# Mix-stage semaphores given a starting count: the shared loop helper, and every wait on the mix semaphores in the Pool, Activation, DVE and PE streams

A Trainium2 kernel in raw Bass, reviewed for correctness before it was run.

## The reference

~~~python
import numpy as np
import jax
import jax.numpy as jnp
def _softmax(x, axis=-1):
    return jax.nn.softmax(x, axis=axis)
def _gelu(x):
    return jax.nn.gelu(x, approximate=True)
def _silu(x):
    return jax.nn.silu(x)
def _sigmoid(x):
    return jax.nn.sigmoid(x)
def _layernorm(x, axis=-1, eps=1e-05):
    m = jnp.mean(x, axis=axis, keepdims=True)
    v = jnp.var(x, axis=axis, keepdims=True)
    return (x - m) / jnp.sqrt(v + eps)
def _scatter_add(tgt, idx, src, axis=0):
    return tgt.at[idx].add(src)
def _segment_sum(src, seg, n):
    return jax.ops.segment_sum(src, seg, n)
kernel_name = 'mk_adj_preln_d2_adj_r2_f375cf'
def setup_inputs(seed: int=0):
    np.random.seed(seed)
    _w = jnp.asarray
    def _rec_inputs():
        import jax
        import jax.numpy as jnp
        _gk = jax.random.key(seed)
        x = -0.0002928 + 1 * jax.random.normal(jax.random.fold_in(_gk, 1), (32, 256, 64), jnp.float32)
        _a = jax.random.bernoulli(jax.random.fold_in(_gk, 2), 0.0078125, (256, 256))
        _a = jnp.logical_or(_a, jnp.swapaxes(_a, -1, -2))
        _a = jnp.logical_or(_a, jnp.eye(256, dtype=bool))
        _af = _a.astype(jnp.float32)
        _af = _af * jax.random.uniform(jax.random.fold_in(_gk, 3), (256, 256), jnp.float32, 0.05, 0.000488281)
        adj = _af
        return (x, adj)
    x, adj = _rec_inputs()
    def _L0_gnn_setup():
        import jax, jax.numpy as jnp
        import numpy as np
        B, N, IN_SIZE, K, OUT = (32, 1024, 64, 2, 64)
        NUM_MATRICES = 2 * K + 1
        key = jax.random.key(seed)
        k1, k2, k3, k4 = jax.random.split(key, 4)
        inputs_and_state = jax.random.normal(k1, (B, N, IN_SIZE), dtype=jnp.float32)
        support0 = jax.random.uniform(k2, (N, N), dtype=jnp.float32) / N
        support1 = jax.random.uniform(k3, (N, N), dtype=jnp.float32) / N
        fan_in, fan_out = (IN_SIZE * NUM_MATRICES, OUT)
        std = 1.414 * np.sqrt(2.0 / (fan_in + fan_out))
        weight = jax.random.normal(k4, (fan_in, fan_out), dtype=jnp.float32) * std
        bias = jnp.zeros((OUT,), dtype=jnp.float32)
        return {'inputs_and_state': inputs_and_state, 'support0': support0, 'support1': support1, 'weight': weight, 'bias': bias}
    _L0_gnn_all = _L0_gnn_setup()
    _L0_gnn_in = {k: v for k, v in _L0_gnn_all.items() if k in ('weight', 'bias')}
    del _L0_gnn_all
    def _L1_gnn_setup():
        import jax, jax.numpy as jnp
        import numpy as np
        NEG_INF = -1e+16
        def gat_layer(x, graph, W, b):
            h = x @ W
            s = jnp.einsum('bnd,bmd->bnm', h, h) * graph
            s = jnp.where(s == 0.0, NEG_INF, s)
            a = jax.nn.softmax(s, axis=2)
            return jnp.einsum('bnm,bmd->bnd', a, h) + b
        key = jax.random.key(seed)
        k1, k2, k3, k4, k5, k6 = jax.random.split(key, 6)
        B, N, C_IN, HID, HEADS, C_OUT = (16, 512, 64, 128, 8, 64)
        flow_x = jax.random.normal(k1, (B, N, C_IN), dtype=jnp.float32)
        graph = jax.random.randint(k2, (N, N), 0, 2).astype(jnp.float32)
        Wh = jax.random.normal(k3, (HEADS, C_IN, HID), dtype=jnp.float32)
        bh = jax.random.normal(k4, (HEADS, HID), dtype=jnp.float32)
        W_out = jax.random.normal(k5, (HID * HEADS, C_OUT), dtype=jnp.float32)
        b_out = jax.random.normal(k6, (C_OUT,), dtype=jnp.float32)
        return {'flow_x': flow_x, 'graph': graph, 'Wh': Wh, 'bh': bh, 'W_out': W_out, 'b_out': b_out}
    _L1_gnn_all = _L1_gnn_setup()
    _L1_gnn_in = {k: v for k, v in _L1_gnn_all.items() if k in ('Wh', 'bh', 'W_out', 'b_out')}
    del _L1_gnn_all
    return {'x': x, 'adj': adj, 'L0_gnn_weight': _L0_gnn_in['weight'], 'L0_gnn_bias': _L0_gnn_in['bias'], 'L1_gnn_Wh': _L1_gnn_in['Wh'], 'L1_gnn_bh': _L1_gnn_in['bh'], 'L1_gnn_W_out': _L1_gnn_in['W_out'], 'L1_gnn_b_out': _L1_gnn_in['b_out']}
def reference(x, adj, L0_gnn_weight, L0_gnn_bias, L1_gnn_Wh, L1_gnn_bh, L1_gnn_W_out, L1_gnn_b_out):
    import jax
    import jax.numpy as jnp
    def _L0_gnn_ref(inputs_and_state, support0, support1, weight, bias):
        import jax, jax.numpy as jnp
        import numpy as np
        B, N, IN_SIZE, K, OUT = (32, 1024, 64, 2, 64)
        NUM_MATRICES = 2 * K + 1
        x0 = inputs_and_state
        x_stack = [x0]
        for support in (support0, support1):
            x1 = jnp.einsum('ij,bjk->bik', support, x0)
            x_stack.append(x1)
            x_prev, x_curr = (x0, x1)
            for _ in range(2, K + 1):
                x2 = 2.0 * jnp.einsum('ij,bjk->bik', support, x_curr) - x_prev
                x_stack.append(x2)
                x_prev, x_curr = (x_curr, x2)
        x_cat = jnp.concatenate(x_stack, axis=-1)
        out = jnp.einsum('bnf,fo->bno', x_cat, weight) + bias
        return out
    def _L1_gnn_ref(flow_x, graph, Wh, bh, W_out, b_out):
        import jax, jax.numpy as jnp
        import numpy as np
        NEG_INF = -1e+16
        def gat_layer(x, graph, W, b):
            h = x @ W
            s = jnp.einsum('bnd,bmd->bnm', h, h) * graph
            s = jnp.where(s == 0.0, NEG_INF, s)
            a = jax.nn.softmax(s, axis=2)
            return jnp.einsum('bnm,bmd->bnd', a, h) + b
        heads = jax.vmap(lambda W, b: gat_layer(flow_x, graph, W, b))(Wh, bh)
        H, B, N, D = heads.shape
        cat = jnp.moveaxis(heads, 0, 2).reshape(B, N, H * D)
        x = jax.nn.leaky_relu(cat, negative_slope=0.01)
        out = gat_layer(x, graph, W_out, b_out)
        return jax.nn.leaky_relu(out, negative_slope=0.01)
    h = jnp.maximum(_layernorm(x, axis=-1), 0.0)
    x = x + _L0_gnn_ref(h, adj, adj, L0_gnn_weight, L0_gnn_bias)
    h = jnp.maximum(_layernorm(x, axis=-1), 0.0)
    x = x + _L1_gnn_ref(h, adj, L1_gnn_Wh, L1_gnn_bh, L1_gnn_W_out, L1_gnn_b_out)
    return x
_drawn_inputs = setup_inputs
def setup_inputs(seed=0):
    import zlib
    import numpy as np
    out = dict(_drawn_inputs(seed))
    spreads = {'L0_gnn_bias': (0.0, 0.1)}
    factors = {'L1_gnn_b_out': 6.597}
    for name, (base, spread) in spreads.items():
        noise = np.random.default_rng([zlib.crc32(name.encode()), seed]).standard_normal(out[name].shape)
        drawn = base * np.exp(spread * noise) if base else spread * noise
        out[name] = jnp.asarray(drawn.astype(out[name].dtype))
    for name, factor in factors.items():
        out[name] = (out[name] * factor).astype(out[name].dtype)
    return out
~~~

## The kernel before

This version passed the check below.

~~~python
import concourse.bass as bass
from concourse import mybir
from contextlib import ExitStack
P = 128
NEG_INF = 1e16
SLOPE = 0.01
EPS = 1e-5
MIX = "mix"
SLOTS = [0, 1, 2, 3, 4, MIX, 5, 6, 7]
LAG_ST, LAG_AV, LAG_CT, LAG_WO = 2, 3, 4, 5
def graph_block(nc, x, adj, l0_w, l0_b, wh, bh, w_out, b_out, out):
    F32 = mybir.dt.float32
    ALU = mybir.AluOpType
    ACT = mybir.ActivationFunctionType
    AX = mybir.AxisListType
    B, N, K = x.shape
    HEADS, _, D = wh.shape
    T = N // P
    NM = l0_w.shape[0] // K
    CB = 8
    CHUNKS = B // CB
    PAIRS = CB // 2
    BK = CB * K
    ctx = ExitStack()
    with ctx:
        def sb(name, shape, dt=F32):
            return ctx.enter_context(nc.sbuf_tensor(name, shape, dt))
        def sem(name):
            return ctx.enter_context(nc.semaphore(name))
        bank = [ctx.enter_context(nc.psum_tensor(f"bank{i}", [P, 512], F32)) for i in range(8)]
        ident = sb("ident", [P, P])
        adj_raw = sb("adj_raw", [P, T, N])
        neg_adj = sb("neg_adj", [P, T, N])
        adj_t = sb("adj_t", [P, T, N])
        l0_raw = sb("l0_raw", [P, NM, K])
        l0_sum = sb("l0_sum", [P, K])
        conv_w = sb("conv_w", [P, 3, P])
        l0_bias = sb("l0_bias", [P, K])
        head_w = sb("head_w", [K, HEADS, D])
        head_b = sb("head_b", [P, HEADS, D])
        out_w = sb("out_w", [P, HEADS, K])
        out_b = sb("out_b", [P, K])
        eps = sb("eps", [P, 1])
        xs = sb("xs", [P, B, T, K])
        xb = sb("xb", [P, 2, CB, T, K])
        hn = sb("hn", [P, 2, T, CB, K])
        sq = sb("sq", [P, T, CB, K])
        ln_sum = sb("ln_sum", [P, CB * T])
        ln_mean = sb("ln_mean", [P, CB * T])
        ln_var = sb("ln_var", [P, CB * T])
        ln_std = sb("ln_std", [P, CB * T])
        ln_rs = sb("ln_rs", [P, CB * T])
        pair_t = sb("pair_t", [P, PAIRS, N])
        conv_c = sb("conv_c", [P, T, BK])
        conv_d = sb("conv_d", [P, T, BK])
        x_t = sb("x_t", [K, B, N])
        ht = sb("ht", [D, 2, N])
        hv = sb("hv", [P, 4, T, D + 1])
        u = sb("u", [P, 2, T, N])
        msk = sb("msk", [P, 2, T, N])
        nv = sb("nv", [P, 2, T, N])
        nmax = sb("nmax", [P, 2, T])
        dd = sb("dd", [P, 2, T, N])
        pt = sb("pt", [P, 2, T, N])
        rs = sb("rs", [P, 2, T])
        cat = sb("cat", [P, 2, T, D])
        catl = sb("catl", [P, 2, T, D])
        cat_t = sb("cat_t", [D, 2, N])
        m_ht = sb("m_ht", [K, N])
        m_hv = sb("m_hv", [P, T, K + 1])
        m_u = sb("m_u", [P, T, N])
        m_msk = sb("m_msk", [P, T, N])
        m_nv = sb("m_nv", [P, T, N])
        m_nmax = sb("m_nmax", [P, T])
        m_dd = sb("m_dd", [P, T, N])
        m_pt = sb("m_pt", [P, T, N])
        m_rs = sb("m_rs", [P, T])
        m_o = sb("m_o", [P, T, K])
        m_l = sb("m_l", [P, T, K])
        HT, HV, SC, ST, AV, CT, WO = bank[0], bank[1], bank[2], bank[3], bank[4], bank[5], bank[6]
        s_ld_x = [sem(f"x_loaded{c}") for c in range(CHUNKS)]
        s_ld_adj = sem("adj_loaded")
        s_ld_w = sem("weights_loaded")
        s_ident0 = sem("ident_zeroed")
        s_const = sem("constants_ready")
        s_w_mix = sem("conv_weights_steps")
        s_negadj = sem("neg_adj_ready")
        s_adj_tp = sem("adj_transposed")
        s_adj_t = sem("adj_t_in_sbuf")
        s_ln = sem("layernorm_step_vector")
        s_ln_m = sem("layernorm_mean")
        s_ln_sq = sem("layernorm_squares")
        s_ln_std = sem("layernorm_std")
        s_hn = sem("layernorm_ready")
        s_xb = sem("residual_with_bias")
        s_pt = sem("pairs_transposed")
        s_pt_sb = sem("pairs_in_sbuf")
        s_cm = sem("conv_matmuls")
        s_cm_sb = sem("conv_in_sbuf")
        s_x1 = sem("x1_ready")
        s_xt = sem("graphs_transposed")
        s_xt_sb = sem("graphs_t_in_sbuf")
        h_ht = sem("head_proj_done")
        h_ht_sb = sem("head_ht_in_sbuf")
        h_tr = sem("head_values_transposed")
        h_hv = sem("head_values_in_sbuf")
        h_sc = sem("head_scores_done")
        h_u = sem("head_scores_weighted")
        h_msk = sem("head_mask_done")
        h_nv = sem("head_masked_max_done")
        h_dd = sem("head_shifted_scores")
        h_st = sem("head_shifted_transposed")
        h_pt = sem("head_exp_done")
        h_av = sem("head_applied")
        h_rs = sem("head_reciprocal")
        h_cat = sem("head_normalised")
        h_lk = sem("head_leaky")
        h_ct = sem("head_cat_transposed")
        h_ct_sb = sem("head_cat_t_in_sbuf")
        h_wo = sem("head_projected_out")
        m_ht_sb = sem("mix_ht_in_sbuf")
        m_tr = sem("mix_values_transposed")
        m_hv_s = sem("mix_values_in_sbuf")
        m_sc = sem("mix_scores_done")
        m_us = sem("mix_scores_weighted")
        m_mk = sem("mix_mask_done")
        m_nvs = sem("mix_masked_max_done")
        m_dds = sem("mix_shifted_scores")
        m_st = sem("mix_shifted_transposed")
        m_pts = sem("mix_exp_done")
        m_av = sem("mix_applied")
        m_rss = sem("mix_reciprocal")
        m_os_first = sem("mix_output_read_out")
        m_os = sem("mix_output_steps")
        m_y = sem("mix_output_ready")
        s_out = sem("outputs_stored")
        s_apart = sem("apart")
        def slot(b, p, lag):
            q = p - lag
            g = b
            if q < 0:
                q += len(SLOTS)
                g = b - 1
            if SLOTS[q] == MIX:
                g = g - 1
            if type(g) is int and not 0 <= g < B:
                return None
            return SLOTS[q], g
        def heads(h, g):
            return g * HEADS + (h + 1)
        def rounds(eng, body):
            body(0)
            with nc.Fori(1, B, engines=[eng]) as b:
                body(b)
            body(B)
        def apart(eng):
            eng.sem_inc(s_apart, 1)
        block = ctx.enter_context(nc.Block())
        @block.sync
        def _(sp):
            xv = x.rearrange("b (p t) k -> p b (t k)", t=T)
            xd = xs[:, :, :, :].rearrange("p b t k -> p b (t k)")
            sp.dma_start(adj_raw[:, :, :], adj.rearrange("(p t) m -> p t m", t=T)).then_inc(s_ld_adj, 16)
            for c in range(CHUNKS):
                sp.dma_start(xd[:, c * CB:(c + 1) * CB, :], xv[:, c * CB:(c + 1) * CB, :]).then_inc(s_ld_x[c], 16)
            ov = out.rearrange("b (p t) k -> p b (t k)", t=T)
            def store(g):
                sp.wait_ge(m_y, g + 1)
                sp.dma_start(ov[:, bass.ds(g, 1), :], xd[:, bass.ds(g, 1), :]).then_inc(s_out, 16)
            with nc.Fori(0, B, engines=[mybir.EngineType.SP]) as g:
                store(g)
            sp.wait_ge(s_out, 16 * B)
        @block.gpsimd
        def _(pool):
            lw = l0_w.rearrange("(m k) o -> k m o", k=K)
            for r in range(2):
                pool.dma_start(l0_raw[r * K:(r + 1) * K, :, :], lw).then_inc(s_ld_w, 16)
            pool.dma_start(l0_bias[:, :], l0_b.partition_broadcast(P)).then_inc(s_ld_w, 16)
            pool.dma_start(head_w[:, :, :], wh.rearrange("h k d -> k h d")).then_inc(s_ld_w, 16)
            pool.dma_start(head_b[:, :, :], bh.partition_broadcast(P)).then_inc(s_ld_w, 16)
            pool.dma_start(out_w[:, :, :], w_out.rearrange("(h d) o -> d h o", d=D)).then_inc(s_ld_w, 16)
            pool.dma_start(out_b[:, :], b_out.partition_broadcast(P)).then_inc(s_ld_w, 16)
            pool.memset(ident[:, :], 0.0).then_inc(s_ident0, 1)
            pool.memset(conv_w[:, :, :], 0.0).then_inc(s_const, 1)
            pool.memset(eps[:, :], EPS).then_inc(s_const, 1)
            pool.memset(hv[:, :, :, D:D + 1], 1.0).then_inc(s_const, 1)
            pool.memset(m_hv[:, :, K:K + 1], 1.0).then_inc(s_const, 1)
            pool.wait_ge(s_ident0, 1)
            pool.affine_select(out=ident[:, :], in_=ident[:, :], compare_op=ALU.not_equal, fill=1.0,
                               base=0, pattern=[[-1, P]], channel_multiplier=1).then_inc(s_const, 1)
            pool.wait_ge(s_ld_w, 7 * 16)
            for c in range(CHUNKS):
                pool.wait_ge(s_ld_x[c], 16)
                if c >= 2:
                    pool.wait_ge(s_x1, T * (c - 1))
                pool.tensor_tensor(xb[:, c % 2, :, :, :].rearrange("p b t k -> p (b t) k"),
                                   xs[:, c * CB:(c + 1) * CB, :, :].rearrange("p b t k -> p (b t) k"),
                                   l0_bias[:, :].unsqueeze(1).broadcast_to([P, CB * T, K]),
                                   ALU.add).then_inc(s_xb, 1)
            def shift(b):
                for p in range(len(SLOTS)):
                    now = slot(b, p, 0)
                    if now is None:
                        continue
                    h, g = now
                    if h == MIX:
                        pool.wait_ge(m_nvs, g + 1)
                        apart(pool)
                        for t in range(T):
                            last = pool.tensor_scalar(m_dd[:, t, :], m_nv[:, t, :], -1.0, m_nmax[:, t:t + 1],
                                                      ALU.mult, ALU.add)
                        last.then_inc(m_dds, 1)
                        continue
                    pool.wait_ge(h_nv, heads(h, g))
                    if not (type(g) is int and heads(h, g) <= 2):
                        pool.wait_ge(h_st, heads(h, g) - 2)
                    apart(pool)
                    for t in range(T):
                        last = pool.tensor_scalar(dd[:, h % 2, t, :], nv[:, h % 2, t, :], -1.0,
                                                  nmax[:, h % 2, t:t + 1], ALU.mult, ALU.add)
                    last.then_inc(h_dd, 1)
            rounds(mybir.EngineType.Pool, shift)
        @block.scalar
        def _(act):
            def ln_act(n):
                act.wait_ge(s_ln, 4 * n + 2)
                act.activation(sq[:, :, :, :], hn[:, n % 2, :, :, :], ACT.Square).then_inc(s_ln_sq, 1)
                act.wait_ge(s_ln, 4 * n + 3)
                act.activation(ln_std[:, :], ln_var[:, :], ACT.Sqrt, scale=1.0 / K, bias=eps[:, :]).then_inc(s_ln_std, 1)
            def adj_copy():
                act.wait_ge(s_adj_tp, 1)
                act.activation(adj_t[:, :, :].rearrange("p t n -> p (t n)"), bank[0][:, :], ACT.Copy).then_inc(s_adj_t, 1)
            def conv_act(c):
                for i in range(2):
                    act.wait_ge(s_pt, 2 * c + i + 1)
                    if c >= 1 and i == 0:
                        act.wait_ge(s_cm, 3 * T * c)
                    act.activation(pair_t[:, 2 * i:2 * i + 2, :].rearrange("p a n -> p (a n)"), bank[i][:, :],
                                   ACT.Copy).then_inc(s_pt_sb, 1)
                for t in range(T):
                    act.wait_ge(s_cm, 3 * T * c + t + 1)
                    act.activation(conv_c[:, t, :], bank[2 + t][:, :], ACT.Copy).then_inc(s_cm_sb, 1)
                for t in range(T):
                    act.wait_ge(s_cm, 3 * T * c + T + t + 1)
                    act.activation(conv_d[:, t, :], bank[4 + t][:, :], ACT.Copy).then_inc(s_cm_sb, 1)
            act.wait_ge(s_const, 5)
            adj_copy()
            ln_act(0)
            ln_act(1)
            for c in range(CHUNKS):
                conv_act(c)
                if c + 2 < CHUNKS:
                    ln_act(c + 2)
            ln_act(CHUNKS)
            ln_act(CHUNKS + 1)
            for i in range(B // 2):
                act.wait_ge(s_xt, i + 1)
                act.activation(x_t[:, 2 * i:2 * i + 2, :].rearrange("k b n -> k (b n)"), bank[i % 2][0:K, :],
                               ACT.Copy).then_inc(s_xt_sb, 1)
                if i % PAIRS == PAIRS - 1 and i // PAIRS + 2 < CHUNKS:
                    ln_act(CHUNKS + i // PAIRS + 2)
            def attend(b):
                for p in range(len(SLOTS)):
                    now, st, av, ct = (slot(b, p, k) for k in (0, LAG_ST, LAG_AV, LAG_CT))
                    if now is not None and now[0] == MIX:
                        act.wait_ge(h_wo, heads(HEADS - 1, now[1]))
                        act.activation(m_ht[:, :], WO[0:K, 0:N], ACT.Copy).then_inc(m_ht_sb, 1)
                    elif now is not None:
                        h, g = now
                        act.wait_ge(h_ht, heads(h, g))
                        if not (type(g) is int and heads(h, g) <= 2):
                            act.wait_ge(h_sc, heads(h, g) - 2)
                        act.activation(ht[:, h % 2, :], HT[:, 0:N], ACT.Copy).then_inc(h_ht_sb, 1)
                    if st is not None:
                        h, g = st
                        if h == MIX:
                            act.wait_ge(m_st, g + 1)
                            act.activation(m_pt[:, :, :].rearrange("p t n -> p (t n)"), ST[:, :], ACT.Exp).then_inc(m_pts, 1)
                        else:
                            act.wait_ge(h_st, heads(h, g))
                            if not (type(g) is int and heads(h, g) <= 2):
                                act.wait_ge(h_av, heads(h, g) - 2)
                            act.activation(pt[:, h % 2, :, :].rearrange("p t n -> p (t n)"), ST[:, :], ACT.Exp)\
                               .then_inc(h_pt, 1)
                    if av is not None and av[0] != MIX:
                        h, g = av
                        act.wait_ge(h_rs, heads(h, g))
                        if not (type(g) is int and heads(h, g) <= 2):
                            act.wait_ge(h_lk, heads(h, g) - 2)
                        for t in range(T):
                            last = act.activation(cat[:, h % 2, t, :], AV[:, t * (D + 1):t * (D + 1) + D], ACT.Copy,
                                                  scale=rs[:, h % 2, t:t + 1])
                        last.then_inc(h_cat, 1)
                    if ct is not None and ct[0] != MIX:
                        h, g = ct
                        act.wait_ge(h_ct, heads(h, g))
                        if not (type(g) is int and heads(h, g) <= 2):
                            act.wait_ge(h_wo, heads(h, g) - 2)
                        act.activation(cat_t[:, h % 2, :], CT[:, 0:N], ACT.Copy).then_inc(h_ct_sb, 1)
            rounds(mybir.EngineType.Activation, attend)
        @block.vector
        def _(dve):
            dve.wait_ge(s_ld_w, 7 * 16)
            dve.wait_ge(s_const, 5)
            dve.tensor_tensor(l0_sum[:, :], l0_raw[:, 2, :], l0_raw[:, 4, :], ALU.add).then_inc(s_w_mix, 1)
            dve.wait_ge(s_w_mix, 1)
            for r in range(2):
                q = slice(r * K, (r + 1) * K)
                dve.tensor_tensor(conv_w[q, 0, q], l0_raw[q, 0, :], l0_sum[q, :], ALU.subtract)
                dve.tensor_tensor(conv_w[q, 1, q], l0_raw[q, 1, :], l0_raw[q, 3, :], ALU.add)
                dve.tensor_scalar(conv_w[q, 2, q], l0_sum[q, :], 2.0, None, ALU.mult).then_inc(s_w_mix, 1)
            dve.wait_ge(s_ld_adj, 16)
            for t in range(T):
                last = dve.tensor_scalar(neg_adj[:, t, :].rearrange("p (s q) -> p s q", s=T),
                                         adj_raw[:, t, :].rearrange("p (q s) -> p s q", s=T), -1.0, None, ALU.mult)
            last.then_inc(s_negadj, 1)
            def layernorm(n, c):
                src = xs[:, c * CB:(c + 1) * CB, :, :].rearrange("p b t k -> p t b k")
                dst = hn[:, n % 2, :, :, :].rearrange("p t b k -> p (t b) k")
                sqv = sq[:, :, :, :].rearrange("p t b k -> p (t b) k")
                def wide(a):
                    return a[:, :].unsqueeze(2).broadcast_to([P, CB * T, K])
                dve.tensor_reduce(ln_sum[:, :].rearrange("p (t b) -> p t b", t=T), src, AX.X, ALU.add).then_inc(s_ln, 1)
                dve.wait_ge(s_ln, 4 * n + 1)
                dve.tensor_scalar(ln_mean[:, :], ln_sum[:, :], 1.0 / K, None, ALU.mult).then_inc(s_ln_m, 1)
                dve.wait_ge(s_ln_m, n + 1)
                dve.tensor_tensor(hn[:, n % 2, :, :, :], src,
                                  wide(ln_mean).rearrange("p (t b) k -> p t b k", t=T), ALU.subtract).then_inc(s_ln, 1)
                dve.wait_ge(s_ln_sq, n + 1)
                dve.tensor_reduce(ln_var[:, :], sqv, AX.X, ALU.add).then_inc(s_ln, 1)
                dve.wait_ge(s_ln_std, n + 1)
                dve.reciprocal(ln_rs[:, :], ln_std[:, :]).then_inc(s_ln, 1)
                dve.wait_ge(s_ln, 4 * n + 4)
                dve.scalar_tensor_tensor(dst, dst, 0.0, wide(ln_rs), ALU.max, ALU.mult).then_inc(s_hn, 1)
            def first_norm(c):
                dve.wait_ge(s_ld_x[c], 16)
                if c >= 2:
                    dve.wait_ge(s_pt, 2 * (c - 1))
                layernorm(c, c)
            first_norm(0)
            first_norm(1)
            for c in range(CHUNKS):
                for t in range(T):
                    dve.wait_ge(s_cm, 3 * T * c + 2 * T + t + 1)
                    dve.wait_ge(s_xb, c + 1)
                    dve.tensor_tensor(xs[:, c * CB:(c + 1) * CB, t, :],
                                      bank[6 + t][:, :].rearrange("p (b k) -> p b k", b=CB),
                                      xb[:, c % 2, :, t, :], ALU.add).then_inc(s_x1, 1)
                if c + 2 < CHUNKS:
                    first_norm(c + 2)
            for c in range(CHUNKS):
                dve.wait_ge(s_x1, T * (c + 1))
                if c >= 2:
                    dve.wait_ge(s_xt, PAIRS * (c - 1))
                layernorm(CHUNKS + c, c)
            def weigh(scores, u_, msk_, nv_, nmax_, s_u, s_m, s_n, count):
                dve.tensor_tensor(u_, scores, neg_adj[:, :, :].rearrange("p t n -> p (t n)"), ALU.mult).then_inc(s_u, 1)
                dve.wait_ge(s_u, count)
                dve.tensor_scalar(msk_, u_, 0.0, NEG_INF, ALU.is_equal, ALU.mult).then_inc(s_m, 1)
                dve.wait_ge(s_m, count)
                apart(dve)
                for t in range(T):
                    q = slice(t * N, (t + 1) * N)
                    last = dve.tensor_tensor_reduce(nv_[:, q], msk_[:, q], u_[:, q], 1.0, 3e38, ALU.add, ALU.min,
                                                    nmax_[:, t:t + 1])
                last.then_inc(s_n, 1)
            def attend(b):
                for p in range(len(SLOTS)):
                    now, av = (slot(b, p, k) for k in (0, LAG_AV))
                    if av is not None:
                        h, g = av
                        if h == MIX:
                            dve.wait_ge(m_av, g + 1)
                            dve.reciprocal(m_rs[:, :], AV[:, K:T * (K + 1):K + 1]).then_inc(m_rss, 1)
                            dve.wait_ge(m_rss, g + 1)
                            for t in range(T):
                                last = dve.scalar_tensor_tensor(m_o[:, t, :], AV[:, t * (K + 1):t * (K + 1) + K],
                                                                m_rs[:, t:t + 1], out_b[:, :], ALU.mult, ALU.add)
                            last.then_inc(m_os_first, 1)
                            dve.wait_ge(m_os_first, g + 1)
                            dve.scalar_tensor_tensor(m_l[:, :, :], m_o[:, :, :], SLOPE, m_o[:, :, :],
                                                     ALU.mult, ALU.max).then_inc(m_os, 1)
                            dve.wait_ge(m_os, g + 1)
                            here = xs[:, bass.ds(g, 1), :, :].rearrange("p b t k -> p (b t) k")
                            dve.tensor_tensor(here, m_l[:, :, :], here, ALU.add).then_inc(m_y, 1)
                        else:
                            dve.wait_ge(h_av, heads(h, g))
                            if not (type(g) is int and heads(h, g) <= 2):
                                dve.wait_ge(h_cat, heads(h, g) - 2)
                            dve.reciprocal(rs[:, h % 2, :], AV[:, D:T * (D + 1):D + 1]).then_inc(h_rs, 1)
                    if now is not None:
                        h, g = now
                        if h == MIX:
                            dve.wait_ge(m_tr, g + 1)
                            dve.tensor_copy(m_hv[:, :, 0:K], HV[:, 0:T * K].rearrange("p (t k) -> p t k", t=T)).then_inc(m_hv_s, 1)
                        else:
                            dve.wait_ge(h_tr, heads(h, g))
                            if not (type(g) is int and heads(h, g) <= 4):
                                dve.wait_ge(h_av, heads(h, g) - 4)
                            dve.tensor_tensor(hv[:, h % 4, :, 0:D], HV[:, 0:T * D].rearrange("p (t d) -> p t d", t=T),
                                              head_b[:, h, :].unsqueeze(1).broadcast_to([P, T, D]),
                                              ALU.add).then_inc(h_hv, 1)
                    if av is not None and av[0] != MIX:
                        h, g = av
                        dve.wait_ge(h_cat, heads(h, g))
                        if not (type(g) is int and heads(h, g) <= 2):
                            dve.wait_ge(h_ct, heads(h, g) - 2)
                        dve.scalar_tensor_tensor(catl[:, h % 2, :, :], cat[:, h % 2, :, :], SLOPE, cat[:, h % 2, :, :],
                                                 ALU.mult, ALU.max).then_inc(h_lk, 1)
                    if now is not None:
                        h, g = now
                        if h == MIX:
                            dve.wait_ge(m_sc, g + 1)
                            if type(g) is not int or g >= 1:
                                dve.wait_ge(m_dds, g)
                            flat = [a[:, :, :].rearrange("p t n -> p (t n)") for a in (m_u, m_msk, m_nv)]
                            weigh(SC[:, :], *flat, m_nmax, m_us, m_mk, m_nvs, g + 1)
                        else:
                            dve.wait_ge(h_sc, heads(h, g))
                            if not (type(g) is int and heads(h, g) <= 2):
                                dve.wait_ge(h_dd, heads(h, g) - 2)
                            flat = [a[:, h % 2, :, :].rearrange("p t n -> p (t n)") for a in (u, msk, nv)]
                            weigh(SC[:, :], *flat, nmax[:, h % 2, :], h_u, h_msk, h_nv, heads(h, g))
            rounds(mybir.EngineType.DVE, attend)
        @block.tensor
        def _(pe):
            pe.wait_ge(s_const, 5)
            pe.wait_ge(s_ld_adj, 16)
            for s in range(T):
                for t in range(T):
                    last = pe.transpose(bank[0][:, s * N + t * P:s * N + (t + 1) * P],
                                        adj_raw[:, t, s:N:T], ident[:, :])
            last.then_inc(s_adj_tp, 1)
            def conv(c):
                pe.wait_ge(s_hn, c + 1)
                for i in range(2):
                    if c == 0 and i == 0:
                        pe.wait_ge(s_adj_t, 1)
                    if c >= 1:
                        pe.wait_ge(s_pt_sb, 2 * (c - 1) + i + 1)
                    for a in range(2):
                        for t in range(T):
                            g = 2 * (2 * i + a)
                            last = pe.transpose(bank[i][:, a * N + t * P:a * N + (t + 1) * P],
                                                hn[:, c % 2, t, g:g + 2, :].rearrange("p b k -> p (b k)"), ident[:, :])
                    last.then_inc(s_pt, 1)
                for step, (source, w) in enumerate([(None, 2), (conv_c, 1), (conv_d, 0)]):
                    for t in range(T):
                        out_bank = bank[2 + 2 * step + t]
                        if step < 2 and c >= 1:
                            pe.wait_ge(s_cm_sb, 2 * T * (c - 1) + T * step + t + 1)
                        if step == 2 and c >= 1:
                            pe.wait_ge(s_x1, T * (c - 1) + t + 1)
                        if source is not None:
                            pe.wait_ge(s_cm_sb, 2 * T * c + T * step)
                            for m in range(T):
                                pe.matmul(out_bank[:, :], adj_t[:, m, t * P:(t + 1) * P], source[:, m, :],
                                          start=(m == 0), stop=False, skip_group_check=True)
                        for a in range(PAIRS):
                            if step == 0:
                                pe.wait_ge(s_pt_sb, 2 * c + a // 2 + 1)
                            if step == 0 and c == 0:
                                pe.wait_ge(s_w_mix, 3)
                            last = pe.matmul(out_bank[:, a * P:(a + 1) * P], pair_t[:, a, t * P:(t + 1) * P],
                                             conv_w[:, w, :], start=(source is None and a == 0),
                                             stop=(a == PAIRS - 1), skip_group_check=True)
                        last.then_inc(s_cm, 1)
            for c in range(CHUNKS):
                conv(c)
            for i in range(B // 2):
                c = i // PAIRS
                pe.wait_ge(s_hn, CHUNKS + c + 1)
                if i >= 2:
                    pe.wait_ge(s_xt_sb, i - 1)
                for a in range(2):
                    for t in range(T):
                        g = 2 * (i % PAIRS) + a
                        last = pe.transpose(bank[i % 2][0:K, a * N + t * P:a * N + (t + 1) * P],
                                            hn[:, (CHUNKS + c) % 2, t, g, :], ident[:, :])
                last.then_inc(s_xt, 1)
            pe.wait_ge(s_xt_sb, B // 2)
            pe.wait_ge(s_negadj, 1)
            def free(b, p, lag, s_head, s_mix):
                for back in (lag + 1, lag + 2):
                    user = slot(b, p, back)
                    if user is not None and user[0] == MIX:
                        pe.wait_ge(s_mix, user[1] + 1)
                    elif user is not None:
                        pe.wait_ge(s_head, heads(*user))
                        return
            def attend(b):
                for p in range(len(SLOTS)):
                    now, st, av, ct, wo = (slot(b, p, k) for k in (0, LAG_ST, LAG_AV, LAG_CT, LAG_WO))
                    if now is not None and now[0] != MIX:
                        h, g = now
                        if not (type(g) is int and heads(h, g) <= 1):
                            pe.wait_ge(h_ht_sb, heads(h, g) - 1)
                        apart(pe)
                        pe.matmul(HT[:, 0:N], head_w[:, h, :],
                                  x_t[:, bass.ds(g, 1), :].rearrange("k b n -> k (b n)"),
                                  start=True, stop=True).then_inc(h_ht, 1)
                    if st is not None:
                        h, g = st
                        mix = h == MIX
                        pe.wait_ge(m_dds if mix else h_dd, g + 1 if mix else heads(h, g))
                        free(b, p, LAG_ST, h_pt, m_pts)
                        src = m_dd if mix else dd[:, h % 2, :, :]
                        for s in range(T):
                            for t in range(T):
                                last = pe.transpose(ST[:, s * N + t * P:s * N + (t + 1) * P],
                                                    src[:, t, s * P:(s + 1) * P], ident[:, :])
                        last.then_inc(m_st if mix else h_st, 1)
                    if av is not None:
                        h, g = av
                        mix = h == MIX
                        w = (K if mix else D) + 1
                        pe.wait_ge(m_pts if mix else h_pt, g + 1 if mix else heads(h, g))
                        pe.wait_ge(m_hv_s if mix else h_hv, g + 1 if mix else heads(h, g))
                        free(b, p, LAG_AV, h_cat, m_os_first)
                        prob = m_pt if mix else pt[:, h % 2, :, :]
                        val = m_hv if mix else hv[:, h % 4, :, :]
                        for t in range(T):
                            for s in range(T):
                                last = pe.matmul(AV[:, t * w:(t + 1) * w], prob[:, s, t * P:(t + 1) * P],
                                                 val[:, s, :], start=(s == 0), stop=(s == T - 1))
                        last.then_inc(m_av if mix else h_av, 1)
                    if now is not None:
                        h, g = now
                        mix = h == MIX
                        w = K if mix else D
                        src = m_ht[:, :] if mix else ht[:, h % 2, :]
                        pe.wait_ge(m_ht_sb if mix else h_ht_sb, g + 1 if mix else heads(h, g))
                        free(b, p, 0, h_hv, m_hv_s)
                        apart(pe)
                        for t in range(T):
                            last = pe.transpose(HV[:, t * w:(t + 1) * w], src[:, t * P:(t + 1) * P], ident[0:w, 0:w])
                        last.then_inc(m_tr if mix else h_tr, 1)
                        free(b, p, 0, h_u, m_us)
                        for t in range(T):
                            last = pe.matmul(SC[:, t * N:(t + 1) * N], src[:, t * P:(t + 1) * P], src,
                                             start=True, stop=True)
                        last.then_inc(m_sc if mix else h_sc, 1)
                    if ct is not None and ct[0] != MIX:
                        h, g = ct
                        pe.wait_ge(h_lk, heads(h, g))
                        if not (type(g) is int and heads(h, g) <= 1):
                            pe.wait_ge(h_ct_sb, heads(h, g) - 1)
                        for t in range(T):
                            last = pe.transpose(CT[:, t * P:(t + 1) * P], catl[:, h % 2, t, :], ident[:, :])
                        last.then_inc(h_ct, 1)
                    if wo is not None and wo[0] != MIX:
                        h, g = wo
                        pe.wait_ge(h_ct_sb, heads(h, g))
                        if h == 0 and (type(g) is not int or g >= 1):
                            pe.wait_ge(m_ht_sb, g)
                        pe.matmul(WO[0:K, 0:N], out_w[:, h, :], cat_t[:, h % 2, :],
                                  start=(h == 0), stop=(h == HEADS - 1), skip_group_check=True).then_inc(h_wo, 1)
            rounds(mybir.EngineType.PE, attend)
_INS = ["x", "adj", "L0_gnn_weight", "L0_gnn_bias", "L1_gnn_Wh", "L1_gnn_bh", "L1_gnn_W_out", "L1_gnn_b_out"]
_OUTS = [((32, 256, 64), "float32")]
def kernel(**inputs):
    import numpy as _np
    import concourse.bacc as _bacc
    from concourse import mybir as _mybir
    from concourse.bass_utils import run_bass_kernel_spmd as _run
    nc = _bacc.Bacc("TRN2", target_bir_lowering=False, num_devices=1)
    arrays, args = {}, []
    for name in _INS:
        a = _np.ascontiguousarray(inputs[name])
        arrays[f"in_{name}_dram"] = a
        args.append(nc.dram_tensor(f"in_{name}_dram", a.shape, _mybir.dt.from_np(a.dtype), kind="ExternalInput").ap())
    for i, (shape, dtype) in enumerate(_OUTS):
        dt = _mybir.dt.from_np(_np.dtype(dtype))
        args.append(nc.dram_tensor(f"out_{i}_dram", shape, dt, kind="ExternalOutput").ap())
    graph_block(nc, *args)
    r = _run(nc, [arrays], core_ids=[0])
    got = tuple(r.results[0][f"out_{i}_dram"] for i in range(len(_OUTS)))
    return got[0]
~~~

## The change

Each semaphore of the mix stage except `m_y` now starts at one: the engine that produces it adds one just before its first round. The value after graph g is therefore `mixes(g)`, which is `g + 2`. Waits on the previous graph become `mixes(g) - 1` and stay positive in the first round, so the guards for the first graph disappear and no wait in the loop asks for zero. Data flow, buffers and arithmetic are meant to stay as they were.

~~~diff
--- before.py
+++ after.py
@@ -147,11 +147,15 @@
                 return None
             return SLOTS[q], g
         def heads(h, g):
             return g * HEADS + (h + 1)
-        def rounds(eng, body):
+        def mixes(g):
+            return g + 2
+        def rounds(eng, engine, body, mix_sems):
+            for s in mix_sems:
+                eng.sem_inc(s, 1)
             body(0)
-            with nc.Fori(1, B, engines=[eng]) as b:
+            with nc.Fori(1, B, engines=[engine]) as b:
                 body(b)
             body(B)
         def apart(eng):
             eng.sem_inc(s_apart, 1)
@@ -203,9 +207,9 @@
                     if now is None:
                         continue
                     h, g = now
                     if h == MIX:
-                        pool.wait_ge(m_nvs, g + 1)
+                        pool.wait_ge(m_nvs, mixes(g))
                         apart(pool)
                         for t in range(T):
                             last = pool.tensor_scalar(m_dd[:, t, :], m_nv[:, t, :], -1.0, m_nmax[:, t:t + 1],
                                                       ALU.mult, ALU.add)
@@ -218,9 +222,9 @@
                     for t in range(T):
                         last = pool.tensor_scalar(dd[:, h % 2, t, :], nv[:, h % 2, t, :], -1.0,
                                                   nmax[:, h % 2, t:t + 1], ALU.mult, ALU.add)
                     last.then_inc(h_dd, 1)
-            rounds(mybir.EngineType.Pool, shift)
+            rounds(pool, mybir.EngineType.Pool, shift, [m_dds])
         @block.scalar
         def _(act):
             def ln_act(n):
                 act.wait_ge(s_ln, 4 * n + 2)
@@ -273,9 +277,9 @@
                         act.activation(ht[:, h % 2, :], HT[:, 0:N], ACT.Copy).then_inc(h_ht_sb, 1)
                     if st is not None:
                         h, g = st
                         if h == MIX:
-                            act.wait_ge(m_st, g + 1)
+                            act.wait_ge(m_st, mixes(g))
                             act.activation(m_pt[:, :, :].rearrange("p t n -> p (t n)"), ST[:, :], ACT.Exp).then_inc(m_pts, 1)
                         else:
                             act.wait_ge(h_st, heads(h, g))
                             if not (type(g) is int and heads(h, g) <= 2):
@@ -296,9 +300,9 @@
                         act.wait_ge(h_ct, heads(h, g))
                         if not (type(g) is int and heads(h, g) <= 2):
                             act.wait_ge(h_wo, heads(h, g) - 2)
                         act.activation(cat_t[:, h % 2, :], CT[:, 0:N], ACT.Copy).then_inc(h_ct_sb, 1)
-            rounds(mybir.EngineType.Activation, attend)
+            rounds(act, mybir.EngineType.Activation, attend, [m_ht_sb, m_pts])
         @block.vector
         def _(dve):
             dve.wait_ge(s_ld_w, 7 * 16)
             dve.wait_ge(s_const, 5)
@@ -369,19 +373,19 @@
                     now, av = (slot(b, p, k) for k in (0, LAG_AV))
                     if av is not None:
                         h, g = av
                         if h == MIX:
-                            dve.wait_ge(m_av, g + 1)
+                            dve.wait_ge(m_av, mixes(g))
                             dve.reciprocal(m_rs[:, :], AV[:, K:T * (K + 1):K + 1]).then_inc(m_rss, 1)
-                            dve.wait_ge(m_rss, g + 1)
+                            dve.wait_ge(m_rss, mixes(g))
                             for t in range(T):
                                 last = dve.scalar_tensor_tensor(m_o[:, t, :], AV[:, t * (K + 1):t * (K + 1) + K],
                                                                 m_rs[:, t:t + 1], out_b[:, :], ALU.mult, ALU.add)
                             last.then_inc(m_os_first, 1)
-                            dve.wait_ge(m_os_first, g + 1)
+                            dve.wait_ge(m_os_first, mixes(g))
                             dve.scalar_tensor_tensor(m_l[:, :, :], m_o[:, :, :], SLOPE, m_o[:, :, :],
                                                      ALU.mult, ALU.max).then_inc(m_os, 1)
-                            dve.wait_ge(m_os, g + 1)
+                            dve.wait_ge(m_os, mixes(g))
                             here = xs[:, bass.ds(g, 1), :, :].rearrange("p b t k -> p (b t) k")
                             dve.tensor_tensor(here, m_l[:, :, :], here, ALU.add).then_inc(m_y, 1)
                         else:
                             dve.wait_ge(h_av, heads(h, g))
@@ -390,9 +394,9 @@
                             dve.reciprocal(rs[:, h % 2, :], AV[:, D:T * (D + 1):D + 1]).then_inc(h_rs, 1)
                     if now is not None:
                         h, g = now
                         if h == MIX:
-                            dve.wait_ge(m_tr, g + 1)
+                            dve.wait_ge(m_tr, mixes(g))
                             dve.tensor_copy(m_hv[:, :, 0:K], HV[:, 0:T * K].rearrange("p (t k) -> p t k", t=T)).then_inc(m_hv_s, 1)
                         else:
                             dve.wait_ge(h_tr, heads(h, g))
                             if not (type(g) is int and heads(h, g) <= 4):
@@ -409,20 +413,19 @@
                                                  ALU.mult, ALU.max).then_inc(h_lk, 1)
                     if now is not None:
                         h, g = now
                         if h == MIX:
-                            dve.wait_ge(m_sc, g + 1)
-                            if type(g) is not int or g >= 1:
-                                dve.wait_ge(m_dds, g)
+                            dve.wait_ge(m_sc, mixes(g))
+                            dve.wait_ge(m_dds, mixes(g) - 1)
                             flat = [a[:, :, :].rearrange("p t n -> p (t n)") for a in (m_u, m_msk, m_nv)]
-                            weigh(SC[:, :], *flat, m_nmax, m_us, m_mk, m_nvs, g + 1)
+                            weigh(SC[:, :], *flat, m_nmax, m_us, m_mk, m_nvs, mixes(g))
                         else:
                             dve.wait_ge(h_sc, heads(h, g))
                             if not (type(g) is int and heads(h, g) <= 2):
                                 dve.wait_ge(h_dd, heads(h, g) - 2)
                             flat = [a[:, h % 2, :, :].rearrange("p t n -> p (t n)") for a in (u, msk, nv)]
                             weigh(SC[:, :], *flat, nmax[:, h % 2, :], h_u, h_msk, h_nv, heads(h, g))
-            rounds(mybir.EngineType.DVE, attend)
+            rounds(dve, mybir.EngineType.DVE, attend, [m_hv_s, m_us, m_mk, m_nvs, m_rss, m_os_first, m_os])
         @block.tensor
         def _(pe):
             pe.wait_ge(s_const, 5)
             pe.wait_ge(s_ld_adj, 16)
@@ -483,9 +486,9 @@
             def free(b, p, lag, s_head, s_mix):
                 for back in (lag + 1, lag + 2):
                     user = slot(b, p, back)
                     if user is not None and user[0] == MIX:
-                        pe.wait_ge(s_mix, user[1] + 1)
+                        pe.wait_ge(s_mix, mixes(user[1]))
                     elif user is not None:
                         pe.wait_ge(s_head, heads(*user))
                         return
             def attend(b):
@@ -501,9 +504,9 @@
                                   start=True, stop=True).then_inc(h_ht, 1)
                     if st is not None:
                         h, g = st
                         mix = h == MIX
-                        pe.wait_ge(m_dds if mix else h_dd, g + 1 if mix else heads(h, g))
+                        pe.wait_ge(m_dds if mix else h_dd, mixes(g) if mix else heads(h, g))
                         free(b, p, LAG_ST, h_pt, m_pts)
                         src = m_dd if mix else dd[:, h % 2, :, :]
                         for s in range(T):
                             for t in range(T):
@@ -513,10 +516,10 @@
                     if av is not None:
                         h, g = av
                         mix = h == MIX
                         w = (K if mix else D) + 1
-                        pe.wait_ge(m_pts if mix else h_pt, g + 1 if mix else heads(h, g))
-                        pe.wait_ge(m_hv_s if mix else h_hv, g + 1 if mix else heads(h, g))
+                        pe.wait_ge(m_pts if mix else h_pt, mixes(g) if mix else heads(h, g))
+                        pe.wait_ge(m_hv_s if mix else h_hv, mixes(g) if mix else heads(h, g))
                         free(b, p, LAG_AV, h_cat, m_os_first)
                         prob = m_pt if mix else pt[:, h % 2, :, :]
                         val = m_hv if mix else hv[:, h % 4, :, :]
                         for t in range(T):
@@ -528,9 +531,9 @@
                         h, g = now
                         mix = h == MIX
                         w = K if mix else D
                         src = m_ht[:, :] if mix else ht[:, h % 2, :]
-                        pe.wait_ge(m_ht_sb if mix else h_ht_sb, g + 1 if mix else heads(h, g))
+                        pe.wait_ge(m_ht_sb if mix else h_ht_sb, mixes(g) if mix else heads(h, g))
                         free(b, p, 0, h_hv, m_hv_s)
                         apart(pe)
                         for t in range(T):
                             last = pe.transpose(HV[:, t * w:(t + 1) * w], src[:, t * P:(t + 1) * P], ident[0:w, 0:w])
@@ -550,13 +553,13 @@
                         last.then_inc(h_ct, 1)
                     if wo is not None and wo[0] != MIX:
                         h, g = wo
                         pe.wait_ge(h_ct_sb, heads(h, g))
-                        if h == 0 and (type(g) is not int or g >= 1):
-                            pe.wait_ge(m_ht_sb, g)
+                        if h == 0:
+                            pe.wait_ge(m_ht_sb, mixes(g) - 1)
                         pe.matmul(WO[0:K, 0:N], out_w[:, h, :], cat_t[:, h % 2, :],
                                   start=(h == 0), stop=(h == HEADS - 1), skip_group_check=True).then_inc(h_wo, 1)
-            rounds(mybir.EngineType.PE, attend)
+            rounds(pe, mybir.EngineType.PE, attend, [m_tr, m_sc, m_st, m_av])
 _INS = ["x", "adj", "L0_gnn_weight", "L0_gnn_bias", "L1_gnn_Wh", "L1_gnn_bh", "L1_gnn_W_out", "L1_gnn_b_out"]
 _OUTS = [((32, 256, 64), "float32")]
 def kernel(**inputs):
     import numpy as _np
~~~

## The check

The check is the build for the chip, then a run in the instruction-level simulator with its race detector on. The run must end, and the outputs must be finite and agree with the reference within bounds. The ways it can end:

A. it passes
B. a data race: two accesses to the same memory (SBUF, PSUM or DRAM) that nothing orders, a PSUM bank conflict among them
C. a semaphore race: a wait that different increments can meet, or an increment or clear that is not ordered with a wait and can change what the wait sees
D. deadlock or hang: instructions wait on each other for ever, whether the build finds the cycle, the simulator stops, or the run times out
E. NaN or inf turns up in an output or on the way
F. wrong values: finite, but they differ from the reference by more than the check allows
G. a read of memory that was never written or still holds another tile's data, or an access out of bounds
H. the build refuses the kernel: no space, an operand or instruction that the hardware rules do not allow, or a check of the builder such as low-precision accumulation
I. the chip stops the program with an error

## The review, before the run

The arithmetic and access patterns are untouched, so the risk lies in the counts, in who increments what, and in the first and last trips.

**Every shifted wait needs its starting increment.** The lists give Pool `[m_dds]`, Activation `[m_ht_sb, m_pts]`, DVE `[m_hv_s, m_us, m_mk, m_nvs, m_rss, m_os_first, m_os]` and PE `[m_tr, m_sc, m_st, m_av]`. These 14 are all the mix semaphores except `m_y`. In each case the listing engine is also the one whose instruction carries the `then_inc`.
- `m_y` gets no starting increment, and the SP store still waits `m_y, g + 1`. These match.
- Pool waits on `m_nvs`, Activation on `m_st`, and DVE on `m_av`, `m_rss`, `m_os_first`, `m_os`, `m_tr` and `m_sc`. All use `mixes(g)`.
- `weigh` receives `mixes(g)` as its count for `m_us` and `m_mk`.
- PE waits on `m_dds`, `m_pts`, `m_hv_s` and `m_ht_sb`, all with `mixes(g)`.
- `free` is called with `m_pts`, `m_os_first`, `m_hv_s` and `m_us`, all of them seeded.

No old `g + 1` remains on a seeded semaphore. The lists hold semaphores, not the similarly named tensors (`m_dd`, `m_pt`, `m_rs`).

**Previous-graph waits.** DVE's `m_dds, mixes(g) - 1` is g+1: one start plus g finished shifts, the same condition as the old `g`. PE's `m_ht_sb, mixes(g) - 1` before the first WO matmul is likewise one start plus g copies. At b=0 it is a new wait for 1, met by Activation's starting increment. Activation has passed that point, because PE first needs `h_ct_sb` from the same Activation rounds.

**First loop trip.** At p=0 the AV slot's `free` looks back 4 and finds MIX with g = b-2, which is -1 at b=1. The old wait was for 0. It is now `m_os_first >= 1`, met by DVE's starting increment. The next `m_os_first` increment needs `m_av` from PE at p=8 of that round, so only the starting increment can meet this wait. `free` then goes on to back=5 and waits for `h_cat` of head 4, as before. The real MIX stages fall at p=5, 7 and 8 with g = b-1, so none runs with g = -1.

**Last trip.** At b=32 the heads of g=32 return None and MIX has g=31. Its waits ask for 33, and 1 + 32 = 33 increments exist.

**Semaphore race.** `sem_inc` is a sequencer instruction. The Trainium skill's "PSUM — Partial Sum Buffer" page warns that such an increment does not prove earlier engine work complete. Here it guards no earlier data: it precedes, in the same stream, every `then_inc` on that semaphore. A wait for 1 can only be met by it. A wait for `mixes(g)` needs the data-carrying completion, so it gives the same edge as before.
- `m_dds` reaches 2 only after DVE has passed its wait for 1 and produced `m_nvs`.
- `m_ht_sb` reaches 2 only after WO head 7, well after PE's wait for 1.

**Deadlock.** The starting increments depend only on each engine's own prologue, which already had to finish before its rounds. No new cycle forms.

**Buffers and PSUM.** HV, SC, ST, AV, CT and WO are protected by the same events. Only the counter offset differs, so `m_ht`, `m_hv`, `m_dd`, `m_pt`, `m_nv` and the restart of WO keep their order.

**Builder.** `eng.sem_inc` is already accepted through `apart`. `engines=[engine]` receives the EngineType and `eng` the stream object; all four call sites pass both in that order. `mixes(g)` on a loop value is the same kind of sum as `heads(h, g)`.

**Numerics and uninitialised reads.** No operand, shape or fill has changed.

The place that deserves the least trust is the mix of a sequencer increment and engine-completion increments on one semaphore, if the detector or the lowering treats the two as unordered. Program order within each engine closes that.

Chances: A 89%, B 2%, C 4%, D 2%, E 0.5%, F 0.5%, G 0.5%, H 1%, I 0.5%.

Forecast: A.

## The result

The version passed the check.

## Why

The change adds one to each of 14 counters and one to the target of each wait on them, and it drops two guards for the first graph. It rests on three points: every shifted wait has one starting increment, no unshifted wait is left behind, and no starting increment can stand in for finished work. The run passed with the race detector on. The reasons below come from the code.

**Coverage.** The four lists given to `rounds` name 14 semaphores: `[m_dds]`, `[m_ht_sb, m_pts]`, seven on DVE and `[m_tr, m_sc, m_st, m_av]`. Each is named by the engine whose instruction carries its `then_inc`. `m_y` is not seeded, and its only wait stays `sp.wait_ge(m_y, g + 1)`.

With `m_tr` left out (not run), its count would reach only 1 for graph 0. DVE, at the MIX slot p=5, would wait for 2 ahead of the copy that increments `m_hv_s`. PE, later in its own order at p=6, would reach `free(b, p, 0, h_hv, m_hv_s)`. DVE would wait for a second PE transpose and PE for the DVE copy, so neither would move.

**AV bank, read by DVE and written again by PE.** At p=0 of round b, `free` looks back four slots, finds MIX with g = b-2 and asks for `mixes(b-2)`, which is b. At b=1 that is 1, the starting increment, and no mix output is yet in the bank. At b=2 it is 2: the starting increment plus `m_os_first` for graph 0, so the reads of AV have finished.

If `free` had kept `user[1] + 1` (not run), round 2 would ask for 1 and the starting increment alone would satisfy it. The later wait there, on `h_cat` of head 4, concerns an older use of AV. PE could then write AV while DVE still read the mix result.

**`m_ht`, written by Activation and read by PE.** The MIX transposes wait for `mixes(g)`. For graph 0 that is 2, which needs the copy itself. The old `g + 1` would have been met by the starting increment, before any write of `m_ht` (not run).

**Waits for the previous graph.** DVE's `m_dds, mixes(g) - 1` is 1 for graph 0. Pool's next increment needs `m_nvs` to reach 2, which DVE produces only after this wait, so only the starting increment can meet it. With `mixes(g)` there (not run), DVE would wait for a Pool shift that needs DVE's own later `m_nvs`.

PE's wait before WO head 0 asks for `mixes(g) - 1`, which is 1 at b=0. Activation's next `m_ht_sb` increment needs `h_wo` of head 7, so again only the starting increment can meet it. In later rounds the value is b+1, already reached by PE's MIX wait in the same slot.

**Last trip.** In `body(B)` MIX has g=31. Its waits on `mixes(g)` ask for 33, and one starting increment plus 32 graphs gives 33.

**Not settled.** The result is one pass. It does not show which of these waits are needed: from round 1 on the WO wait repeats an earlier PE wait, and other edges may imply the `m_dds` wait. Nor does it show any gain from removing waits for zero, because the version before also passed.

## On a chip

Nothing shown ran on a chip. The "PSUM — Partial Sum Buffer" page of the Trainium skill says that a sequencer instruction's increment does not prove earlier engine work complete; by the code the starting increments guard no data, and every shifted wait that guards data still needs an increment attached to the engine instruction. The same page says that a bank collision on silicon raises an error and can corrupt data, so the bank ordering still deserves a run there.

## The review in hindsight

The forecast was right. The deciding step was to match the four lists against every wait: 14 seeded semaphores, each raised by the engine that lists it, `m_y` left alone with its old target, and no `g + 1` left on a seeded one.

The second step that carried weight was asking which increment can meet each wait for 1. The review showed for `m_dds`, `m_ht_sb` and `m_os_first` that the next increment lies behind the wait itself. It also found the one place where a wait in the loop uses g = -1, the AV `free` at p=0 of b=1.

One closing is weaker than it need be. For the mix of sequencer and engine increments it ends with "Program order within each engine closes that." The firmer ground is its own earlier argument: a wait for 1 has only one possible source, and a wait for `mixes(g)` needs the sum, whichever increment lands first. The review also did not note that for b of 1 or more the WO wait repeats the value PE has just waited for in the MIX slot.

## What to carry to other kernels

When a semaphore is given a starting count, list every wait on it, helpers such as `free` included, and check that each target moved by the same amount. For each wait that the starting increment alone can meet, check that no data is guarded there and that the next increment is ordered after the starting one or cannot arrive before the wait is passed. Then work out the first trip, where indices can go negative, and the last trip, where the total must reach the largest target.
